# A change to a kernel

A Trainium2 kernel in raw Bass. Each change is traced through the code before it is run; then its result is given, and at the end why.

## The reference

~~~python
import numpy as np
import jax
import jax.numpy as jnp
def _softmax(x, axis=-1):
    return jax.nn.softmax(x, axis=axis)
def _gelu(x):
    return jax.nn.gelu(x, approximate=True)
def _silu(x):
    return jax.nn.silu(x)
def _sigmoid(x):
    return jax.nn.sigmoid(x)
def _layernorm(x, axis=-1, eps=1e-05):
    m = jnp.mean(x, axis=axis, keepdims=True)
    v = jnp.var(x, axis=axis, keepdims=True)
    return (x - m) / jnp.sqrt(v + eps)
def _scatter_add(tgt, idx, src, axis=0):
    return tgt.at[idx].add(src)
def _segment_sum(src, seg, n):
    return jax.ops.segment_sum(src, seg, n)
kernel_name = 'mk_xattn_ffn_d1_seqx_r8_baec4b'
def setup_inputs(seed: int=0):
    np.random.seed(seed)
    _w = jnp.asarray
    def _rec_inputs():
        import jax
        import jax.numpy as jnp
        _rk = jax.random.key(seed)
        x = -0.0002928 + 1 * jax.random.normal(jax.random.fold_in(_rk, 1), (4, 256, 128), jnp.float32)
        _lenS = 256 - jax.random.randint(jax.random.fold_in(_rk, 7), (4,), 0, max(1, 256 // 4) + 1, jnp.int32)
        _lenS2 = 1601 - jax.random.randint(jax.random.fold_in(_rk, 8), (4,), 0, max(1, 1601 // 4) + 1, jnp.int32)
        _ctx_1024P = jax.random.normal(jax.random.fold_in(_rk, 11), (4, 16, 128), jnp.float32)
        _ctx_1024c = jax.random.dirichlet(jax.random.fold_in(_rk, 511), 0.3 * jnp.ones((16,), jnp.float32), (4, 1601))
        _ctx_1024t = jnp.einsum('bsk,bkd->bsd', _ctx_1024c, _ctx_1024P)
        _ctx_1024t = _ctx_1024t * jax.lax.rsqrt(jnp.mean(jnp.square(_ctx_1024t)) + 1e-12) * 0.953939
        ctx_1024 = -1.39393e-06 + 0.999914 * (_ctx_1024t + 0.3 * jax.random.normal(jax.random.fold_in(_rk, 611), (4, 1601, 128), jnp.float32))
        return (x, ctx_1024)
    x, ctx_1024 = _rec_inputs()
    def _L0_xattn_setup():
        import math
        import jax, jax.numpy as jnp
        import numpy as np
        N_HEADS = 16
        TOPK_FACTOR = 0.5
        key = jax.random.key(seed)
        ks = jax.random.split(key, 11)
        B, L, D = (2, 256, 128)
        s = 0.02
        return {'q': jax.random.normal(ks[0], (B, L, D), jnp.float32), 'k': jax.random.normal(ks[1], (B, L, D), jnp.float32), 'v': jax.random.normal(ks[2], (B, L, D), jnp.float32), 'Wq': jax.random.normal(ks[3], (D, D), jnp.float32) * s, 'bq': jnp.zeros((D,), jnp.float32), 'Wk': jax.random.normal(ks[4], (D, D), jnp.float32) * s, 'bk': jnp.zeros((D,), jnp.float32), 'Wv': jax.random.normal(ks[5], (D, D), jnp.float32) * s, 'bv': jnp.zeros((D,), jnp.float32), 'Wo': jax.random.normal(ks[6], (D, D), jnp.float32) * s, 'bo': jnp.zeros((D,), jnp.float32)}
    _L0_xattn_all = _L0_xattn_setup()
    _L0_xattn_in = {k: v for k, v in _L0_xattn_all.items() if k in ('Wq', 'bq', 'Wk', 'bk', 'Wv', 'bv', 'Wo', 'bo')}
    del _L0_xattn_all
    def _L0_ffn_setup():
        import jax, jax.numpy as jnp
        import numpy as np
        LN_EPS = 1e-12
        key = jax.random.key(seed)
        ks = jax.random.split(key, 8)
        B, S, H, I, E = (4, 256, 128, 512, 8)
        sH = 1.0 / np.sqrt(H)
        sI = 1.0 / np.sqrt(I)
        return {'hidden_states': jax.random.normal(ks[0], (B, S, H), dtype=jnp.float32), 'Wr': jax.random.uniform(ks[1], (E, H), jnp.float32, -sH, sH), 'W1': jax.random.uniform(ks[2], (E, H, I), jnp.float32, -sH, sH), 'b1': jax.random.uniform(ks[3], (E, I), jnp.float32, -sH, sH), 'Wo': jax.random.uniform(ks[4], (I, H), jnp.float32, -sI, sI), 'bo': jax.random.uniform(ks[5], (H,), jnp.float32, -sI, sI), 'gamma': jnp.ones((H,), jnp.float32), 'beta': jnp.zeros((H,), jnp.float32)}
    _L0_ffn_all = _L0_ffn_setup()
    _L0_ffn_in = {k: v for k, v in _L0_ffn_all.items() if k in ('Wr', 'W1', 'b1', 'Wo', 'bo', 'gamma', 'beta')}
    del _L0_ffn_all
    return {'x': x, 'ctx_1024': ctx_1024, 'L0_xattn_Wq': _L0_xattn_in['Wq'], 'L0_xattn_bq': _L0_xattn_in['bq'], 'L0_xattn_Wk': _L0_xattn_in['Wk'], 'L0_xattn_bk': _L0_xattn_in['bk'], 'L0_xattn_Wv': _L0_xattn_in['Wv'], 'L0_xattn_bv': _L0_xattn_in['bv'], 'L0_xattn_Wo': _L0_xattn_in['Wo'], 'L0_xattn_bo': _L0_xattn_in['bo'], 'L0_ffn_Wr': _L0_ffn_in['Wr'], 'L0_ffn_W1': _L0_ffn_in['W1'], 'L0_ffn_b1': _L0_ffn_in['b1'], 'L0_ffn_Wo': _L0_ffn_in['Wo'], 'L0_ffn_bo': _L0_ffn_in['bo'], 'L0_ffn_gamma': _L0_ffn_in['gamma'], 'L0_ffn_beta': _L0_ffn_in['beta']}
def reference(x, ctx_1024, L0_xattn_Wq, L0_xattn_bq, L0_xattn_Wk, L0_xattn_bk, L0_xattn_Wv, L0_xattn_bv, L0_xattn_Wo, L0_xattn_bo, L0_ffn_Wr, L0_ffn_W1, L0_ffn_b1, L0_ffn_Wo, L0_ffn_bo, L0_ffn_gamma, L0_ffn_beta):
    import jax
    import jax.numpy as jnp
    def _L0_xattn_ref(q, k, v, Wq, bq, Wk, bk, Wv, bv, Wo, bo):
        import math
        import jax, jax.numpy as jnp
        import numpy as np
        N_HEADS = 16
        TOPK_FACTOR = 0.5
        B, Lq, D = q.shape
        Lk = k.shape[1]
        H = N_HEADS
        d_k = D // H
        Q = (q @ Wq.T + bq).reshape(B, Lq, H, d_k).transpose(0, 2, 1, 3)
        K = (k @ Wk.T + bk).reshape(B, Lk, H, d_k).transpose(0, 2, 1, 3)
        V = (v @ Wv.T + bv).reshape(B, Lk, H, d_k).transpose(0, 2, 1, 3)
        scores = jnp.einsum('bhqd,bhkd->bhqk', Q, K) / math.sqrt(d_k)
        topk = max(1, int(TOPK_FACTOR * Lk))
        topk_scores, topk_idx = jax.lax.top_k(scores, topk)
        sm = jax.nn.softmax(topk_scores, axis=-1)
        b_idx = jnp.arange(B)[:, None, None, None]
        h_idx = jnp.arange(H)[None, :, None, None]
        q_idx = jnp.arange(Lq)[None, None, :, None]
        attn = jnp.zeros_like(scores).at[b_idx, h_idx, q_idx, topk_idx].set(sm)
        ctx = jnp.einsum('bhqk,bhkd->bhqd', attn, V)
        ctx = ctx.transpose(0, 2, 1, 3).reshape(B, Lq, H * d_k)
        return ctx @ Wo.T + bo
    def _L0_ffn_ref(hidden_states, Wr, W1, b1, Wo, bo, gamma, beta):
        import jax, jax.numpy as jnp
        import numpy as np
        LN_EPS = 1e-12
        B, S, H = hidden_states.shape
        E = Wr.shape[0]
        x = hidden_states.reshape(-1, H)
        router_logits = x @ Wr.T
        expert_idx = jnp.argmax(jax.nn.softmax(router_logits, axis=-1), axis=-1)
        inter = jnp.zeros((x.shape[0], W1.shape[2]), dtype=x.dtype)
        for e in range(E):
            mask = (expert_idx == e)[:, None].astype(x.dtype)
            inter = inter + mask * jax.nn.gelu(x @ W1[e] + b1[e], approximate=False)
        y = inter @ Wo + bo + x
        mu = jnp.mean(y, axis=-1, keepdims=True)
        var = jnp.mean(jnp.square(y - mu), axis=-1, keepdims=True)
        out = (y - mu) * jax.lax.rsqrt(var + LN_EPS) * gamma + beta
        return out.reshape(B, S, H)
    x = x + _L0_xattn_ref(_layernorm(x, axis=-1), ctx_1024, ctx_1024, L0_xattn_Wq, L0_xattn_bq, L0_xattn_Wk, L0_xattn_bk, L0_xattn_Wv, L0_xattn_bv, L0_xattn_Wo, L0_xattn_bo)
    x = x + _L0_ffn_ref(_layernorm(x, axis=-1), L0_ffn_Wr, L0_ffn_W1, L0_ffn_b1, L0_ffn_Wo, L0_ffn_bo, L0_ffn_gamma, L0_ffn_beta)
    return x
_drawn_inputs = setup_inputs
def setup_inputs(seed=0):
    import zlib
    import numpy as np
    out = dict(_drawn_inputs(seed))
    spreads = {'L0_xattn_bq': (0.0, 2.0),
     'L0_xattn_bk': (0.0, 2.0),
     'L0_xattn_bv': (0.0, 0.1),
     'L0_xattn_bo': (0.0, 0.1),
     'L0_ffn_gamma': (1.0, 0.2),
     'L0_ffn_beta': (0.0, 0.1)}
    factors = {'L0_xattn_Wq': 5.948, 'L0_xattn_Wk': 5.331, 'L0_ffn_b1': 6.172, 'L0_ffn_bo': 3.989}
    for name, (base, spread) in spreads.items():
        noise = np.random.default_rng([zlib.crc32(name.encode()), seed]).standard_normal(out[name].shape)
        drawn = base * np.exp(spread * noise) if base else spread * noise
        out[name] = jnp.asarray(drawn.astype(out[name].dtype))
    for name, factor in factors.items():
        out[name] = (out[name] * factor).astype(out[name].dtype)
    return out
~~~

## The kernel

This version passes the check below. Parts that the changes do not touch are left out, as marked.

~~~python
from contextlib import ExitStack
import numpy as np
import concourse.bass as bass
from concourse import mybir
F32 = mybir.dt.float32
BF16 = mybir.dt.bfloat16
I32 = mybir.dt.int32
ALU = mybir.AluOpType
ACT = mybir.ActivationFunctionType
AX = mybir.AxisListType
P = 128
B, L, D = 4, 256, 128
NK = 1601
H, DH = 16, 8
TOPK = NK // 2
NI, NE = 512, 8
KC = 13
KR = NK - (KC - 1) * P
QT = L // P
G = 2 * QT
NG = B * H * QT // G
NT = B * H * QT
RING = 3
HR = 8
VD = DH + 1
PART = DH * 3
NSEG = 8
SEG = NK // NSEG
NV = 24
AIM = 8
LEAN = 0.2
SHIFT = 1.0
# ... lines 33 to 47 stand in the diff
        def sem(name):
            return es.enter_context(nc.semaphore(name))
        k_parts = nc.dram_tensor("k_parts", [B * H * PART, NK], BF16).ap()
        q_parts = [nc.dram_tensor(f"q_parts{g}", [B * H * PART, L], BF16).ap() for g in range(3)]
        tops = nc.dram_tensor("tops", [NG, P, G * 2], BF16).ap()
        SN, PN = RING * G * NK, KC * L
        arena = sb("arena", [P, SN + 2 * PN])
        S = arena[:, 0:SN]
        PT = [arena[:, SN + i * PN:SN + (i + 1) * PN].rearrange("p (c q) -> p c q", c=KC) for i in range(2)]
        y = [sb(f"y{i}", [P, NK]) for i in range(2)]
        drop = [sb(f"drop{i}", [P, NK], BF16) for i in range(G)]
        signs = sb("signs", [P, G, NK], mybir.dt.int8)
        kst_flat = sb("kst", [P, HR * NK], BF16)
# ... lines 61 to 66 stand in the diff
        hit = sb("hit", [P, G, NV - 1])
        pick = sb("pick", [P, 2 * G, NV - 1])
# ... lines 69 to 74 left out
        bad = sb("bad", [P, G])
        bad2 = sb("bad2", [P, G])
        badf = sb("badf", [1, 1])
        badi = sb("badi", [1, G + 1], I32)
# ... lines 79 to 94 left out
        lo, hi, mid, cnt, keep, w0, w1, w2 = (sb(n, [P, 1]) for n in ("lo", "hi", "mid", "cnt", "keep", "w0", "w1", "w2"))
# ... lines 96 to 98 left out
        ranks = sb("ranks", [P, NV - 1])
        firsts = sb("firsts", [P, NE])
        ones = sb("ones", [P, 1])
# ... lines 102 to 108 stand in the diff
        used = [0]
        def carve(n, dt=F32):
            a = arena[:, used[0]:used[0] + n]
            used[0] += n
            if dt == BF16:
                a = a.bitcast(BF16)
            return a
# ... lines 116 to 142 left out
        T = QT * P
# ... lines 144 to 160 left out
        wfs = carve(NI // P * D).rearrange("p (c d) -> p c d", c=NI // P)
        hT = [carve(NI * QT).rearrange("p (c q) -> p c q", c=NI // P) for _ in range(2)]
        assert used[0] <= G * NK
# ... lines 164 to 169 stand in the diff
            return (V_all[:, e, c * P:c * P + P] if c < 3 else
                    V_all[:, NE + e // 3, e % 3 * P:e % 3 * P + P])
# ... lines 172 to 179 left out
        s_const = sem("s_const")
# ... lines 181 to 215 left out
        s_ev = sem("s_ev")
# ... lines 217 to 221 left out
        s_badc = sem("s_badc")
        s_bad = sem("s_bad")
        s_sel = sem("s_sel")
        s_msk = sem("s_msk")
        s_x = sem("s_x")
        s_exp = sem("s_exp")
# ... lines 228 to 234 stand in the diff
        s_epk = sem("s_epk")
# ... lines 236 to 256 left out
        s_ads = sem("s_ads")
        s_st2 = sem("s_st2")
        s_sd2 = sem("s_sd2")
# ... lines 260 to 270 stand in the diff
            return ps[:, CHAIN[b], 0:T]
        def ps_up(b, c):
            return ps[:, UP[b] + c // 2, c % 2 * T:c % 2 * T + T]
        ps_down = ps[:, 7, 0:T]
        ps_mask = ps[:, 2, 0:T]
        def S_at(g, k, a=0, n=NK):
            at = (g % RING * G + k) * NK + a
# ... lines 278 to 288 left out
        def _(sp):
# ... lines 290 to 292 left out
            def stacked(n):
                if n >= HR:
                    sp.wait_ge(s_x, XN * (n - HR + 1))
# ... lines 296 to 298 left out
                for g in range(3):
                    at = slice(PART * g, PART * (g + 1))
                    sp.dma_start(kst[at, n % HR, :], k_parts[rows, :]).then_inc(s_stk, 16)
                    sp.dma_start(qst[at, n % HR, :], q_parts[g][rows, :]).then_inc(s_stk, 16)
# ... lines 303 to 313 left out
            def inputs(b):
# ... lines 315 to 319 left out
                sp.dma_start(xin[i], x[b * L:b * L + L, :].rearrange("(t p) d -> p t d", p=P)).then_inc(s_pin[i], 16)
                sp.dma_start(cx[i][:, 0:KC - 1, 0:D],
                             ctx[b * NK:b * NK + full, :].rearrange("(c p) d -> p c d", p=P)).then_inc(s_pin[i], 16)
                sp.dma_start(cx[i][0:KR, KC - 1, 0:D], ctx[b * NK + full:(b + 1) * NK, :]).then_inc(s_pin[i], 16)
# ... lines 324 to 326 left out
            for dst, src in ((ident[:], ident_in), (wq, WqT), (bkc[:], column(bk)),
                             (bvb, bv.rearrange("(a d) -> a d", a=1).broadcast_to([P, D]))):
                sp.dma_start(dst, src).then_inc(s_w, 16)
# ... lines 330 to 339 stand in the diff
                    sp.wait_ge(s_pout[b % 2], 12 * 16)
# ... lines 341 to 345 left out
                for g in range(3):
                    dst = q_parts[g][rows, :].rearrange("(r j) q -> r j q", j=3)
                    for j in range(3):
                        sp.dma_start(dst[:, j, :], qp[b % 2][g]).then_inc(s_pout[b % 2], 16)
# ... lines 350 to 352 left out
                dst = k_parts[rows, :].rearrange("(r j) k -> r j k", j=3)
                for j in range(3):
                    sp.dma_start(dst[:, j, :], kp[b % 2][j]).then_inc(s_pout[b % 2], 16)
            for i in range(2):
# ... lines 357 to 363 stand in the diff
                        sp.dma_start(V_all[:, NE + e // 3, 0:n * P].rearrange("p (e n) -> p e n", e=n),
                                     W1[e:e + n, :, 3 * P:].rearrange("e d n -> d e n")).then_inc(s_ew, 16)
                if s == NG:
                    sp.wait_ge(s_msk, G * (NG - RING + 1))
                    for b in range(B):
                        sp.dma_start(xb[b].rearrange("p (n d) -> p n d", n=QT),
                                     x[b * T:b * T + T, :].rearrange("(n p) d -> p n d", p=P)).then_inc(s_ex, 16)
# ... lines 371 to 376 stand in the diff
            for s in range(NG + 4):
                on = stages(s)
                if on[1]:
# ... lines 380 to 385 left out
            for b in range(B):
                sp.wait_ge(s_fin, b + 1)
                sp.dma_start(out[b * T:b * T + T, :].rearrange("(n p) d -> p n d", p=P),
                             ey[b].rearrange("p (n d) -> p n d", n=QT)).then_inc(s_out, 16)
            sp.wait_ge(s_out, 16 * B)
        @block.gpsimd
        def _(pool):
# ... lines 393 to 473 left out
            def settle(g):
# ... lines 475 to 509 left out
                pool.tensor_tensor(bad[:], bad[:], nxt, ALU.add).then_inc(s_badr, 1)
            pool.wait_ge(s_st0, B)
            for s in range(NG + 4):
                on = stages(s)
# ... lines 514 to 518 left out
                if s == NG:
                    pool.wait_ge(s_ex, 16 * B)
                    for h in range(B):
                        pool.tensor_tensor(xb[h].rearrange("p (n d) -> p n d", n=QT),
                                           xb[h].rearrange("p (n d) -> p n d", n=QT),
                                           bob[:].unsqueeze(1).broadcast_to([P, QT, D]), ALU.add).then_inc(s_exb, 1)
# ... lines 525 to 530 left out
                if on[2]:
                    settle(s - 2)
# ... lines 533 to 545 stand in the diff
            act.wait_ge(s_w, 16 * NW)
            for b in range(B + 1):
# ... lines 548 to 550 left out
                if b > 0:
                    act.wait_ge(s_kr, b)
                    act.activation(kp[(b - 1) % 2][1], kres, ACT.Copy).then_inc(s_k1, 1)
                if b < B:
# ... lines 555 to 559 left out
                    act.activation(kp[b % 2][0], psf[:, 0:NK], ACT.Identity, bias=bkc[:]).then_inc(s_kc, 1)
# ... lines 561 to 563 left out
                if b < B:
                    act.wait_ge(s_pxt, b + 1)
                    act.activation(xnT, ps[:, 6, 0:L], ACT.Copy).then_inc(s_pxc, 1)
            act.wait_ge(s_st0, B)
            def count(g, r, k):
                t = g * G + k
                if r == 0:
                    if k == 0 and g >= 1:
                        act.wait_ge(s_cnt[3], G * g)
                    act.wait_ge(s_ev, t + 1)
                else:
                    act.wait_ge(s_thr[r], t + 1)
                act.activation(signs[:, k, :], S_at(g, k), ACT.Sign, bias=trial[:, col(t)], scale=-1.0,
                               accum_out=sgn[r % 2][:, col(t)]).then_inc(s_cnt[r], 1)
            def weights(g, i):
# ... lines 579 to 589 stand in the diff
            def deviation(h):
                act.wait_ge(s_st1, h + 1)
                act.activation(estd[h], eag[h][:, :, 1], ACT.Sqrt, bias=eps5[:]).then_inc(s_sd1, 1)
            def normed_T(h):
                act.wait_ge(s_xt, h + 1)
                act.activation(xnT2[h], ps_chain(h), ACT.Copy).then_inc(s_xc, 1)
            def choice_T(h):
                act.wait_ge(s_ot, h + 1)
                act.activation(oneT_b[h], ps_chain(h)[0:NE, :], ACT.Copy)
                act.activation(oneT[h], ps_chain(h)[0:NE, :], ACT.Copy).then_inc(s_oc, 1)
# ... lines 600 to 606 left out
            def early_parts(s, k):
                for b in range(B - 1):
                    if (s, k) == (NG, 1):
                        heads_back(b)
                    if (s, k) == (NG, 2):
                        deviation(b)
                    if (s, k) == (NG, 3):
                        normed_T(b)
                    if (s, k) == (NG + 1, 0):
                        choice_T(b)
                if (s, k) == (NG + 3, 0):
# ... lines 618 to 634 stand in the diff
            normed_T(3)
# ... lines 636 to 640 left out
        def _(pe):
            pe.wait_ge(s_w, 16 * NW)
            def values(b, first, last, done):
# ... lines 644 to 649 left out
                for c in range(first, last):
                    m = P if c < KC - 1 else KR
                    mm = pe.matmul(ps[0:m, 4 + (c - first) // 4, (c - first) % 4 * D:(c - first) % 4 * D + D],
                                   cT[b % 2][:, c * P:c * P + m], wv, start=True, stop=True)
                mm.then_inc(done, 1)
            def keys(b, first):
                if b > 0:
                    pe.wait_ge(s_kc, b)
                for c in range(first, first + 2):
                    n = min(512, NK - 512 * c)
                    mm = pe.matmul(ps[:, c, 0:n], wk, cT[b % 2][:, 512 * c:512 * c + n], start=True, stop=True)
                if first == 2:
                    mm.then_inc(s_k, 1)
# ... lines 663 to 682 left out
            def queries(b):
# ... lines 684 to 691 left out
                for c in range(KC):
                    m = P if c < KC - 1 else KR
                    mm = pe.matmul(ps[:, 7, 0:D + 1], cx[b % 2][0:m, c, 0:D], cx[b % 2][0:m, c, :],
                                   start=(c == 0), stop=(c == KC - 1))
                mm.then_inc(s_m, 1)
                pe.wait_ge(s_pxc, b + 1)
                pe.matmul(ps[:, 6, 0:L], wq, xnT, start=True, stop=True).then_inc(s_q, 1)
# ... lines 699 to 718 left out
            def weights(g, i):
                x = g * 2 * XN + i
                h, j = i // XN, i % XN
# ... lines 722 to 729 stand in the diff
                    m = P if c < KC - 1 else KR
                    q = (c - XC * j) * L
                    pe.matmul(ps_x(x)[0:m, q:q + L], kst[0:3 * PART + 2, n % HR, c * P:c * P + m],
                              qst[0:3 * PART + 2, n % HR, :], start=True, stop=False)
                    for t in range(QT):
# ... lines 735 to 755 stand in the diff
                if k % QT == 0:
                    pe.wait_ge(s_stk, 96 * (n + 1))
                if t >= 1:
                    pe.wait_ge(s_ev, t)
                for a in range(0, NK, 512):
                    m = min(512, NK - a)
                    mm = pe.matmul(psf[:, a:a + m], qst[0:3 * PART, n % HR, k % QT * P:k % QT * P + P],
                                   kst[0:3 * PART, n % HR, a:a + m], start=True, stop=True)
                mm.then_inc(s_sc, 1)
            def heads_back(h):
                pe.wait_ge(s_hn, h + 1)
                if h == 3:
                    pe.wait_ge(s_exp, 2 * XN * NG)
                for t in range(QT):
                    mm = pe.transpose(ps_chain(h)[:, t * P:t * P + P], ecn[h][:, t * P:t * P + P], ident[:])
                mm.then_inc(s_hb, 1)
            def project(h):
                pe.wait_ge(s_hc, h + 1)
                for t in range(QT):
                    mm = pe.matmul(ps_chain(h)[:, t * P:t * P + P], ecnT[h][:, t * P:t * P + P], wo[:],
                                   start=True, stop=True)
                mm.then_inc(s_wo, 1)
            def normed_T(h):
                pe.wait_ge(s_xn, h + 1)
                for t in range(QT):
                    mm = pe.transpose(ps_chain(h)[:, t * P:t * P + P], xn2[h][:, t * P:t * P + P], ident[:])
                mm.then_inc(s_xt, 1)
            def route(h):
                pe.wait_ge(s_xc, h + 1)
                for t in range(QT):
                    mm = pe.matmul(ps_chain(h)[:, t * NE:t * NE + NE], xnT2[h][:, t * P:t * P + P], wr[:],
                                   start=True, stop=True)
                mm.then_inc(s_rt, 1)
            def choice_T(h):
                pe.wait_ge(s_one, h + 1)
                for t in range(QT):
                    mm = pe.transpose(ps_chain(h)[0:NE, t * P:t * P + P], eone[h][:, t, :], ident[:])
# ... lines 793 to 801 left out
            def up(h, e):
                if e == 0:
# ... lines 804 to 807 left out
                    if h == 2:
                        pe.wait_ge(s_exp, 2 * XN * NG)
# ... lines 810 to 817 left out
                for c in range(NI // P):
                    mm = pe.matmul(ps_up(h, c), w1_at(e, c), xm[e % 2][:, 0:T],
                                   start=False, stop=(e == NE - 1 and c % 2 == 1))
                mm.then_inc(s_xu, 1)
# ... lines 822 to 828 stand in the diff
                    for c in range(NI // P):
                        mm = pe.matmul(ps_down[:, t * P:t * P + P], hT[h][:, c, t * P:t * P + P], wfs[:, c, :],
                                       start=(c == 0), stop=(c == NI // P - 1))
                mm.then_inc(s_dn, 1)
            def early_parts(s, k):
                for b in range(B - 1):
                    if (s, k) == (NG, 0):
                        heads_back(b)
                    if (s, k) == (NG, 1):
                        project(b)
                    if (s, k) == (NG, 2):
                        normed_T(b)
                    if (s, k) == (NG, 3):
                        route(b)
                if (s, k) == (NG + 1, 0):
                    for b in range(B - 1):
                        choice_T(b)
                if s == NG + 1 and k > 0:
                    up(0, k - 1)
                if s == NG + 2:
                    up(0, 3 + k)
                if (s, k) == (NG + 3, 0):
                    up(0, 7)
# ... lines 852 to 892 stand in the diff
                    early_parts(s, 3)
# ... lines 894 to 914 left out
        def _(dve):
# ... lines 916 to 996 left out
            for b in range(B + 1):
# ... lines 998 to 1002 left out
                if b == 0:
                    dve.wait_ge(s_w, 16 * NW)
                    dve.wait_ge(s_const, 16 * NCONST)
# ... lines 1006 to 1019 left out
                if b < B:
# ... lines 1021 to 1026 stand in the diff
                t = g * G + k
                dve.wait_ge(s_cnt[3], t + 1)
                sc = S_at(g, k)
                dve.scalar_tensor_tensor(y[k % 2][:], sc, trial[:, col(t)], sc, ALU.is_le, ALU.mult)
            def candidates(k):
                dve.drain()
                for i in range(NSEG):
                    e = (i + 1) * SEG if i < NSEG - 1 else NK
                    dve.max(cand[:, k, 8 * i:8 * i + 8], y[k % 2][:, i * SEG:e])
            def order(g):
                dve.drain()
                for i in range(3):
# ... lines 1039 to 1043 left out
                    if i < 2:
# ... lines 1045 to 1047 left out
                        if i == 0:
                            dve.tensor_scalar(rank[:], rank[:], 2.0 ** 23, -2.0 ** 23, ALU.add, ALU.add)
                        dve.drain()
                dve.drain().then_inc(s_top, 1)
# ... lines 1052 to 1058 stand in the diff
                dve.tensor_tensor(w0[:], mid[:], top_s, ALU.max)
                dve.drain()
                dve.tensor_tensor(hi[:], hi[:], mid[:], ALU.add)
# ... lines 1062 to 1064 left out
                with dve.Fori(0, BISECT):
                    dve.tensor_tensor(mid[:], lo[:], hi[:], ALU.add)
# ... lines 1067 to 1073 stand in the diff
                    dve.tensor_scalar(w0[:], keep[:], 1.0, BIG, ALU.subtract, ALU.mult)
                    dve.tensor_tensor(w1[:], keep[:], mid[:], ALU.mult)
# ... lines 1076 to 1081 left out
                    dve.drain()
                    dve.tensor_tensor(hi[:], hi[:], w2[:], ALU.min)
# ... lines 1084 to 1114 stand in the diff
                for t in range(QT):
                    ins = dve.tensor_tensor(ecn[h][:, t * P:t * P + P].rearrange("p (a d) -> p a d", d=DH),
# ... lines 1117 to 1160 left out
            def add_up(h):
                dve.wait_ge(s_ads, 2 * h + 2)
                dve.wait_ge(s_dn, h + 1)
                dve.tensor_tensor(ey[h], ps_down, xnb[h], ALU.add)
                dve.drain()
# ... lines 1166 to 1171 stand in the diff
                    q = slice(t * P, t * P + P)
# ... lines 1173 to 1179 stand in the diff
                for b in range(B - 1):
                    if (s, k) == (NG, 0):
                        divide(b)
                    if (s, k) == (NG, 1):
                        residual(b)
                    if (s, k) == (NG, 2):
                        norm(b)
                    if (s, k) == (NG + 1, 0):
                        choose(b)
                if s == NG + 1 and k > 0:
                    tokens(0, k - 1)
                if s == NG + 2:
                    tokens(0, 3 + k)
                if (s, k) == (NG + 3, 0):
                    tokens(0, 7)
# ... lines 1195 to 1202 stand in the diff
                dve.drain()
# ... lines 1204 to 1211 stand in the diff
                rows = dve.value_load(badi[0:1, G:G + 1], min_val=0, max_val=G * MOST)
# ... lines 1213 to 1224 left out
            def mask(g, k):
                if g >= 1:
                    dve.wait_ge(s_x, (2 * (g - 1) + k // QT + 1) * XN)
                dve.tensor_scalar(drop[k][:], S_at(g, k), thr[:, col(g * G + k)], -BIG,
                                  ALU.is_lt, ALU.mult).then_inc(s_msk, 1)
            for s in range(NG + 4):
# ... lines 1231 to 1244 stand in the diff
                    mask(s - 3, 2)
                    mask(s - 3, 3)
# ... lines 1247 to 1268 stand in the diff
                    highest(s)
# ... lines 1270 to 1294 left out
def kernel(**inputs):
# ... lines 1296 to 1300 left out
    arrays = {
# ... lines 1302 to 1311 left out
        "ident": np.eye(P, dtype=np.float32),
        "blocks": (head_of[:, None] == head_of[None, :]).astype(np.float32),
# ... lines 1314 to 1319 stand in the diff
    for name in arrays:
        arrays[name] = np.ascontiguousarray(arrays[name])
# ... lines 1322 to 1326 left out
~~~

## The check

Each version is built for the chip and then run in the instruction-level simulator with its race detector on. The run must end, and the outputs must be finite and agree with the reference within bounds. A version can fail by a data race, a semaphore race, a deadlock, NaN or inf, wrong values, a read of memory that it has not written, or a refusal by the build. The simulator fills memory that was never written with NaN and refuses most reads of bytes that still belong to an earlier tile.

## Change 1, to the kernel above

~~~diff
--- before.py
+++ after.py
@@ -33,15 +33,16 @@
 SLOPE = 1.0 / (2 * NK * 0.4)
 STIFF0, STIFF1 = 400.0, 600.0
 AIMED = float(NK - 2 * (TOPK - AIM))
-XC = 4
-XN = 4
+XC = 2
+XN = 7
+XB = 3
 BISECT = 48
 BIG = 1e30
 LOST = 1024.0
 MOST = P * (int(LOST) + 1)
 QSCALE = float(1.0 / np.sqrt(DH))
 def build(nc, x, ctx, ctxT, WqT, bq, WkT, bk, WvT, bv, WoT, bo, WrT, W1, b1, Wf, bf, gamma, beta,
-          ident_in, blocks_in, heads_in, ranks_in, firsts_in, picks_in, out):
+          ident_in, blocks_in, heads_in, ranks_in, firsts_in, adds_in, picks_in, out):
     with ExitStack() as es:
         def sb(name, shape, dt=F32):
             return es.enter_context(nc.sbuf_tensor(name, shape, dt))
@@ -61,6 +62,8 @@
         kst = kst_flat[:].rearrange("p (a k) -> p a k", a=HR)
         qst = sb("qst", [P, HR, L], BF16)
         V_all = sb("V_all", [P, KC, B * H * VD])
+        parts = [sb(f"parts{i}", [P, L]) for i in range(2)]
+        adds = sb("adds", [P, VD])
         heads_q = sb("heads_q", [P, NG * G * VD])
         cand = sb("cand", [P, G, NSEG * 8])
         top = sb("top", [P, G, NV])
@@ -102,7 +105,7 @@
         wo = sb("wo", [P, D])
         wr = sb("wr", [P, NE])
         bqc, bkc = sb("bqc", [P, 1]), sb("bkc", [P, 1])
-        bob, bfb, gab, beb = (sb(n, [P, D]) for n in ("bob", "bfb", "gab", "beb"))
+        bob = sb("bob", [P, D])
         eps5, eps12 = sb("eps5", [P, 1]), sb("eps12", [P, 1])
         ps = es.enter_context(nc.psum_tensor("ps", [P, 8, 512], F32))
         psf = ps[:].rearrange("p a b -> p (a b)")
@@ -164,6 +167,7 @@
         carve_from(1)
         hT += [carve(NI * QT).rearrange("p (c q) -> p c q", c=NI // P) for _ in range(2)]
         xnb, x1b, ey = (each(T) for _ in range(3))
+        bfb, gab, beb = (carve(D) for _ in range(3))
         assert used[0] <= 2 * G * NK
         assert NE + (NE + 2) // 3 < KC and NI == 4 * P and B == 4 and 3 * P <= (B - 1) * H * VD
         def w1_at(e, c):
@@ -228,7 +232,11 @@
         s_tw = sem("s_tw")
         s_tst = sem("s_tst")
         s_tld = sem("s_tld")
+        s_pz = sem("s_pz")
+        s_late = sem("s_late")
         s_av = sem("s_av")
+        s_pt = sem("s_pt")
+        s_cb = sem("s_cb")
         s_ao = sem("s_ao")
         s_ex = sem("s_ex")
         s_ew = sem("s_ew")
@@ -260,11 +268,13 @@
         s_fin = sem("s_fin")
         s_out = sem("s_out")
         NW = 6
-        NCONST = 11
-        ps_heads = ps[:, 3, P:P + G * VD]
-        ps_bad = ps[0:1, 7, 0:G]
+        NCONST = 9
+        ps_parts = ps[:, 7, 0:L]
+        ps_heads = ps[:, 7, L:L + QT * VD]
         def ps_x(x):
-            return psf[:, (4 + x % 2 * 2) * 512:(6 + x % 2 * 2) * 512]
+            return ps[:, 4 + x % XB, :]
+        def ps_bad(g):
+            return ps_x(g * 2 * XN)[0:1, 0:G]
         CHAIN = [0, 1, 2, 6]
         UP = [0, 0, 4, 0]
         def ps_chain(b):
@@ -330,10 +340,9 @@
             for dst, src in ((bqc[:], column(bq)), (blocks, blocks_in), (heads1[:], heads_in)):
                 sp.dma_start(dst, src).then_inc(s_const, 16)
             inputs(1)
-            for dst, src in ((ranks, ranks_in), (firsts, firsts_in), (wo, WoT), (wr, WrT)):
+            for dst, src in ((ranks, ranks_in), (firsts, firsts_in), (adds, adds_in), (wo, WoT), (wr, WrT)):
                 sp.dma_start(dst[:, :], src).then_inc(s_const, 16)
-            for dst, src in ((bob, bo), (bfb, bf), (gab, gamma), (beb, beta)):
-                sp.dma_start(dst[:, :], src.rearrange("(a d) -> a d", a=1).broadcast_to([P, D])).then_inc(s_const, 16)
+            sp.dma_start(bob[:], bo.rearrange("(a d) -> a d", a=1).broadcast_to([P, D])).then_inc(s_const, 16)
             for b in range(B):
                 rows = slice(b * H * PART, (b + 1) * H * PART)
                 if b >= 2:
@@ -357,7 +366,7 @@
                 sp.wait_ge(s_pout[i], 12 * 16 * (B // 2))
             def epilogue_loads(s):
                 if s == NG - 1:
-                    sp.wait_ge(s_av, NT // B * (B - 1))
+                    sp.wait_ge(s_av, NT // QT // B * (B - 1))
                     sp.dma_start(V_all[:, 0:NE, 0:3 * P], W1[:, :, 0:3 * P].rearrange("e d n -> d e n")).then_inc(s_ew, 16)
                     for e in range(0, NE, 3):
                         n = min(3, NE - e)
@@ -371,6 +380,10 @@
                     sp.dma_start(b1s[0:NE, :], b1).then_inc(s_ew, 16)
                     sp.wait_ge(s_x, 2 * XN * (NG - 2))
                     sp.dma_start(picks, picks_in).then_inc(s_epk, 16)
+                if s == NG + 2:
+                    sp.wait_ge(s_msk, NT)
+                    for dst, src in ((bfb, bf), (gab, gamma), (beb, beta)):
+                        sp.dma_start(dst, src.rearrange("(a d) -> a d", a=1).broadcast_to([P, D])).then_inc(s_late, 16)
                 if s == NG + 1:
                     sp.wait_ge(s_msk, G * (NG - RING + 2))
                     sp.dma_start(wfs, Wf.rearrange("(c p) d -> p c d", p=P)).then_inc(s_ew, 16)
@@ -533,13 +546,13 @@
                 if s == NG:
                     pool.wait_ge(s_epk, 16)
                     pool.tensor_copy(picks_b, picks).then_inc(s_epb, 1)
-            pool.wait_ge(s_msk, NT)
+            pool.wait_ge(s_late, 48)
             for h in range(B):
                 pool.wait_ge(s_xn, h + 1)
                 for dst, src, vec in ((xnb, xn2, bfb), (x1b, x1, beb)):
                     pool.tensor_tensor(dst[h].rearrange("p (n d) -> p n d", n=QT),
                                        src[h].rearrange("p (n d) -> p n d", n=QT),
-                                       vec[:].unsqueeze(1).broadcast_to([P, QT, D]), ALU.add).then_inc(s_ads, 1)
+                                       vec.unsqueeze(1).broadcast_to([P, QT, D]), ALU.add).then_inc(s_ads, 1)
         @block.scalar
         def _(act):
             act.wait_ge(s_cset1, 1)
@@ -579,11 +592,21 @@
                 x = g * 2 * XN + i
                 h, j = i // XN, i % XN
                 if j == 0 and g >= 1:
-                    act.wait_ge(s_av, (g - 1) * G + (h + 1) * QT)
+                    act.wait_ge(s_av, (g - 1) * 2 + h + 1)
                 act.wait_ge(s_x, x + 1)
                 n, m = (XC, P) if j < XN - 1 else (KC - XC * j, KR)
                 act.activation(PT[h][0:m, XC * j:XC * j + n, :],
                                ps_x(x)[0:m, 0:n * L].rearrange("p (c q) -> p c q", c=n), ACT.Exp).then_inc(s_exp, 1)
+            def copy_parts(g, h):
+                n = g * 2 + h
+                act.wait_ge(s_av, n + 1)
+                if n >= 2:
+                    act.wait_ge(s_cb, n - 1)
+                act.activation(parts[h][:], ps_parts, ACT.Copy).then_inc(s_pt, 1)
+            def heads_out(g, h):
+                n = g * 2 + h
+                act.wait_ge(s_cb, n + 1)
+                act.activation(heads_q[:, n * QT * VD:(n + 1) * QT * VD], ps_heads, ACT.Copy).then_inc(s_ao, 1)
             def heads_back(h):
                 act.wait_ge(s_hb, h + 1)
                 act.activation(ecnT[h], ps_chain(h), ACT.Copy).then_inc(s_hc, 1)
@@ -618,17 +641,43 @@
                     gelu(0)
             for s in range(NG + 4):
                 on = stages(s)
-                if on[1]:
-                    for k in range(G):
-                        count(s - 1, 0, k)
-                for i in range(2 * XN):
+                def counts(r, h):
+                    if on[1]:
+                        for k in range(h * QT, h * QT + QT):
+                            count(s - 1, r, k)
+                def exps(first, last):
                     if on[3]:
-                        weights(s - 3, i)
-                    if on[1] and i < 6:
-                        count(s - 1, 1 + i // 2, i % 2 * 2)
-                        count(s - 1, 1 + i // 2, i % 2 * 2 + 1)
-                    if s >= NG and i % 2 == 1:
-                        early_parts(s, i // 2)
+                        for i in range(first, last):
+                            weights(s - 3, i)
+                counts(0, 0)
+                if on[4]:
+                    copy_parts(s - 4, 1)
+                counts(0, 1)
+                counts(1, 0)
+                if on[4]:
+                    heads_out(s - 4, 1)
+                counts(1, 1)
+                exps(0, 3)
+                counts(2, 0)
+                exps(3, 6)
+                if s >= NG:
+                    early_parts(s, 0)
+                counts(2, 1)
+                exps(6, 9)
+                if s >= NG:
+                    early_parts(s, 1)
+                counts(3, 0)
+                exps(9, 12)
+                if on[3]:
+                    copy_parts(s - 3, 0)
+                if s >= NG:
+                    early_parts(s, 2)
+                counts(3, 1)
+                exps(12, 14)
+                if on[3]:
+                    heads_out(s - 3, 0)
+                if s >= NG:
+                    early_parts(s, 3)
             heads_back(3)
             deviation(3)
             last_deviation(0)
@@ -722,8 +771,8 @@
                 n = g * 2 + h
                 if i == 0:
                     pe.wait_ge(s_tld, 64 * (g + 1))
-                if x >= 2:
-                    pe.wait_ge(s_exp, x - 1)
+                if x >= XB:
+                    pe.wait_ge(s_exp, x - XB + 1)
                 if j == 0:
                     pe.wait_ge(s_msk, (n + 1) * QT)
                 for c in range(XC * j, min(XC * j + XC, KC)):
@@ -735,21 +784,31 @@
                         mm = pe.matmul(ps_x(x)[0:m, q + t * P:q + t * P + P], drop[h * QT + t][:, c * P:c * P + m],
                                        ident_b[:], start=False, stop=(t == QT - 1))
                 mm.then_inc(s_x, 1)
-            def head(g, k):
-                h = k // QT
+            def values_of(g, h):
                 n = g * 2 + h
                 pe.wait_ge(s_exp, (n + 1) * XN)
-                if k == 0 and g >= 1:
-                    pe.wait_ge(s_ao, g)
+                if n >= 1:
+                    pe.wait_ge(s_ao, n)
+                else:
+                    pe.wait_ge(s_pz, 1)
                 for c in range(KC):
                     m = P if c < KC - 1 else KR
-                    mm = pe.matmul(ps_heads[:, k * VD:k * VD + VD], PT[h][0:m, c, k % QT * P:k % QT * P + P],
-                                   V_all[0:m, c, n * VD:n * VD + VD],
-                                   start=(c == 0), stop=(c == KC - 1))
+                    at = c % 4 * 32
+                    mm = pe.matmul(ps_parts[at:at + VD, :], V_all[0:m, c, n * VD:n * VD + VD], PT[h][0:m, c, :],
+                                   start=(c < 4), stop=(c >= KC - 4))
                 mm.then_inc(s_av, 1)
+            def add_parts(g, h):
+                n = g * 2 + h
+                pe.wait_ge(s_pt, n + 1)
+                for t in range(QT):
+                    mm = pe.matmul(ps_heads[:, t * VD:t * VD + VD], parts[h][:, t * P:t * P + P], adds[:],
+                                   start=True, stop=True)
+                mm.then_inc(s_cb, 1)
             def marks(g):
                 pe.wait_ge(s_badr, g + 1)
-                pe.matmul(ps_bad, ones[:], bad[:], start=True, stop=True).then_inc(s_badc, 1)
+                if g >= 1:
+                    pe.wait_ge(s_exp, g * 2 * XN - XB + 1)
+                pe.matmul(ps_bad(g), ones[:], bad[:], start=True, stop=True).then_inc(s_badc, 1)
             def scores(s, k):
                 t = s * G + k
                 n = s * 2 + k // QT
@@ -822,7 +881,7 @@
             def down(h):
                 pe.wait_ge(s_gl, NI // P * (h + 1))
                 if h == 0:
-                    pe.wait_ge(s_exp, 2 * XN * NG)
+                    pe.wait_ge(s_ao, 2 * NG)
                 else:
                     pe.wait_ge(s_st2, h)
                 for t in range(QT):
@@ -852,41 +911,36 @@
             scores(0, 0)
             for s in range(NG + 4):
                 on = stages(s)
-                if s == NG:
-                    pe.wait_ge(s_ev, NT)
+                def exps(first, last):
+                    if on[3]:
+                        for i in range(first, last):
+                            weights(s - 3, i)
+                if on[4]:
+                    values_of(s - 4, 1)
+                if on[0]:
+                    scores(s, 1)
+                if on[4]:
+                    add_parts(s - 4, 1)
                 if on[3]:
                     marks(s - 3)
-                if on[4]:
-                    head(s - 4, 2)
-                if on[3]:
-                    weights(s - 3, 0)
-                if on[4]:
-                    head(s - 4, 3)
-                if on[3]:
-                    weights(s - 3, 1)
-                if on[0]:
-                    scores(s, 1)
+                exps(0, 6)
                 if s >= NG:
                     early_parts(s, 0)
-                if on[3]:
-                    weights(s - 3, 2)
-                    weights(s - 3, 3)
                 if on[0]:
                     scores(s, 2)
+                exps(6, 9)
                 if s >= NG:
                     early_parts(s, 1)
                 if on[3]:
-                    head(s - 3, 0)
-                    head(s - 3, 1)
-                    weights(s - 3, 4)
-                    weights(s - 3, 5)
+                    values_of(s - 3, 0)
                 if on[0]:
                     scores(s, 3)
+                exps(9, 12)
+                if on[3]:
+                    add_parts(s - 3, 0)
                 if s >= NG:
                     early_parts(s, 2)
-                if on[3]:
-                    weights(s - 3, 6)
-                    weights(s - 3, 7)
+                exps(12, 14)
                 if on[5]:
                     scores(s + 1, 0)
                 if s >= NG:
@@ -1021,6 +1075,7 @@
                     query_parts(b)
                 if b > 0:
                     search_starts(b - 1)
+            dve.memset(ps_parts, 0.0).then_inc(s_pz, 1)
             for i in range(2):
                 dve.wait_ge(s_pout[i], 12 * 16 * (B // 2))
             def select(g, k):
@@ -1052,7 +1107,7 @@
             def bisect(g, k):
                 sc = S_dyn(g, k)
                 top_s = nmax[:, col_dyn(g, k)]
-                dve.tensor_scalar(y[1][:], sc, 1.0, None, ALU.mult, ALU.min, accum_out=lo[:])
+                dve.tensor_scalar(y[0][:], sc, 1.0, None, ALU.mult, ALU.min, accum_out=lo[:])
                 dve.tensor_scalar(mid[:], top_s, -1.0, None, ALU.mult)
                 dve.drain()
                 dve.tensor_tensor(hi[:], mid[:], lo[:], ALU.subtract)
@@ -1067,7 +1122,7 @@
                     dve.drain()
                     dve.tensor_scalar(mid[:], mid[:], 0.5, None, ALU.mult)
                     dve.drain()
-                    dve.tensor_scalar(y[1][:], sc, mid[:], None, ALU.is_ge, ALU.add, accum_out=cnt[:])
+                    dve.tensor_scalar(y[0][:], sc, mid[:], None, ALU.is_ge, ALU.add, accum_out=cnt[:])
                     dve.drain()
                     dve.tensor_scalar(keep[:], cnt[:], TOPK - 0.5, None, ALU.is_ge)
                     dve.drain()
@@ -1084,31 +1139,28 @@
                     dve.drain()
             def break_tie(g, k, above, under):
                 sc = S_dyn(g, k)
-                dve.tensor_scalar(y[1][:], sc, hi[:], None, above, ALU.add, accum_out=cnt[:])
+                dve.tensor_scalar(y[0][:], sc, hi[:], None, above, ALU.add, accum_out=cnt[:])
                 dve.drain()
                 dve.tensor_scalar(keep[:], cnt[:], -1.0, float(TOPK), ALU.mult, ALU.add)
-                dve.tensor_scalar(y[1][:], sc, lo[:], 0.5, ALU.is_ge, ALU.mult)
-                dve.drain()
-                dve.scalar_tensor_tensor(y[1][:], sc, hi[:], y[1][:], under, ALU.mult)
-                dve.drain()
-                dve.tensor_tensor_scan(y[1][:], y[1][:], y[1][:], 0.0, ALU.add, ALU.add)
-                dve.drain()
-                dve.tensor_scalar(y[1][:], y[1][:], keep[:], -BIG, ALU.is_gt, ALU.mult)
-                dve.drain()
-                dve.scalar_tensor_tensor(y[1][:], sc, hi[:], y[1][:], under, ALU.mult)
-                dve.drain()
-                dve.tensor_tensor(sc, sc, y[1][:], ALU.add)
+                dve.tensor_scalar(y[0][:], sc, lo[:], 0.5, ALU.is_ge, ALU.mult)
+                dve.drain()
+                dve.scalar_tensor_tensor(y[0][:], sc, hi[:], y[0][:], under, ALU.mult)
+                dve.drain()
+                dve.tensor_tensor_scan(y[0][:], y[0][:], y[0][:], 0.0, ALU.add, ALU.add)
+                dve.drain()
+                dve.tensor_scalar(y[0][:], y[0][:], keep[:], -BIG, ALU.is_gt, ALU.mult)
+                dve.drain()
+                dve.scalar_tensor_tensor(y[0][:], sc, hi[:], y[0][:], under, ALU.mult)
+                dve.drain()
+                dve.tensor_tensor(sc, sc, y[0][:], ALU.add)
                 dve.tensor_copy(thr[:, col_dyn(g, k)], lo[:])
                 dve.drain()
-            def heads_out(g):
-                dve.wait_ge(s_av, G * (g + 1))
-                dve.tensor_copy(heads_q[:, g * G * VD:(g + 1) * G * VD], ps_heads).then_inc(s_ao, 1)
             def by_tile(a):
                 return a.rearrange("p (n d) -> p n d", d=D)
             def divide(h):
                 a = h * H * QT
                 dve.drain()
-                dve.wait_ge(s_ao, NG // B * (h + 1))
+                dve.wait_ge(s_ao, 2 * NG // B * (h + 1))
                 hq = heads_q[:, a * VD:(a + H * QT) * VD].rearrange("p (a t d) -> p t a d", t=QT, d=VD)
                 dve.reciprocal(rz[h].rearrange("p (t a) -> p t a", t=QT), hq[:, :, :, DH])
                 dve.drain()
@@ -1166,6 +1218,8 @@
                 statistics(ey, h).then_inc(s_st2, 1)
             def finish(h):
                 dve.wait_ge(s_sd2, h + 1)
+                if h == 0:
+                    dve.wait_ge(s_late, 48)
                 dve.reciprocal(estd[h], estd[h])
                 dve.drain()
                 for t in range(QT):
@@ -1173,7 +1227,7 @@
                     dve.tensor_scalar(ey[h][:, q], ey[h][:, q], eag[h][:, t, 0:1], estd[h][:, t:t + 1],
                                       ALU.subtract, ALU.mult)
                 dve.drain()
-                dve.tensor_tensor(by_tile(ey[h]), by_tile(ey[h]), gab[:].unsqueeze(1).broadcast_to([P, QT, D]), ALU.mult)
+                dve.tensor_tensor(by_tile(ey[h]), by_tile(ey[h]), gab.unsqueeze(1).broadcast_to([P, QT, D]), ALU.mult)
                 dve.drain()
                 dve.tensor_tensor(ey[h], ey[h], x1b[h], ALU.add).then_inc(s_fin, 1)
             def early_parts(s, k):
@@ -1195,8 +1249,6 @@
             def evict(s, k):
                 t = s * G + k
                 dve.wait_ge(s_sc, t + 1)
-                if k == 2 and s >= 3:
-                    dve.wait_ge(s_av, (s - 3) * G + 2)
                 dve.tensor_scalar(S_at(s, k), psf[:, 0:NK], shift[:, col(t)], None,
                                   ALU.add, ALU.max, accum_out=mx[:, s % 2, col(k)]).then_inc(s_ev, 1)
             def highest(s):
@@ -1204,8 +1256,8 @@
                 dve.tensor_scalar(nmax[:, col(s * G, G)], mx[:, s % 2, :], -1.0, None, ALU.mult).then_inc(s_nm, 1)
             def verify(g):
                 dve.wait_ge(s_badc, g + 1)
-                dve.tensor_copy(badi[:, 0:G], ps_bad)
-                dve.tensor_reduce(badf[:], ps_bad, AX.X, ALU.add)
+                dve.tensor_copy(badi[:, 0:G], ps_bad(g))
+                dve.tensor_reduce(badf[:], ps_bad(g), AX.X, ALU.add)
                 dve.drain()
                 dve.tensor_copy(badi[:, G:G + 1], badf[:])
                 dve.drain()
@@ -1231,38 +1283,37 @@
                 on = stages(s)
                 if on[2]:
                     select(s - 2, 0)
+                    candidates(0)
+                if on[0]:
+                    evict(s, 0)
+                if on[2]:
+                    select(s - 2, 1)
                 if on[3]:
                     verify(s - 3)
                     mask(s - 3, 0)
                     mask(s - 3, 1)
                 if on[2]:
-                    candidates(0)
-                if on[4]:
-                    heads_out(s - 4)
-                if on[0]:
-                    evict(s, 0)
+                    candidates(1)
                 if on[3]:
                     mask(s - 3, 2)
                     mask(s - 3, 3)
+                if on[0]:
+                    evict(s, 1)
                 if s >= NG:
                     early_parts(s, 0)
                 if on[2]:
-                    select(s - 2, 1)
-                    candidates(1)
+                    select(s - 2, 2)
+                    candidates(2)
                 if on[0]:
-                    evict(s, 1)
+                    evict(s, 2)
                 if s >= NG:
                     early_parts(s, 1)
                 if on[2]:
-                    select(s - 2, 2)
-                    candidates(2)
                     select(s - 2, 3)
-                if on[0]:
-                    evict(s, 2)
+                    candidates(3)
                 if s >= NG:
                     early_parts(s, 2)
                 if on[2]:
-                    candidates(3)
                     order(s - 2)
                 if on[0]:
                     evict(s, 3)
@@ -1314,6 +1365,7 @@
         "heads": (head_of[:, None] == np.arange(H)[None, :]).astype(np.float32),
         "ranks": np.tile(np.arange(1, NV, dtype=np.float32), (P, 1)),
         "firsts": np.tile(np.arange(NE, 0, -1, dtype=np.float32), (P, 1)),
+        "adds": np.tile(np.eye(32, VD, dtype=np.float32), (4, 1)),
         "picks": np.repeat(np.eye(NE, dtype=np.float32), P, axis=1),
     }
     args = []
~~~

### Trace

1. Hunks in order.
 - Constants: XC 4→2, XN 4→7, new XB=3; new input `adds_in`.
 - SBUF: `parts` x2 and `adds` added; `bfb, gab, beb` move from own tensors into the arena.
 - New semaphores s_pz, s_late, s_pt, s_cb; NCONST 11→9.
 - PSUM: `ps_parts` bank 7 columns 0:256, `ps_heads` bank 7 columns 256:274 (was bank 3), `ps_x` banks 4,5,6 in turn, `ps_bad(g)` inside `ps_x(14g)`.
 - SP: constant loads, s_av count at NG-1, new late loads at NG+2.
 - Pool: waits s_late, not s_msk.
 - ACT: s_av count, `copy_parts`, `heads_out`, new order.
 - PE: `values_of`, `add_parts`, `marks`, waits by XB, `down` wait, new order.
 - DVE: memset of `ps_parts`, y[1]→y[0] in the repair, `heads_out` removed, waits in `divide`/`finish`, evict wait removed, new order.
 - Host: "adds".

2. Chunks. j=0..5 takes c=2j,2j+1 with m=128; j=6 takes `range(12, min(14, 13))`, one chunk, and ACT has n=13-12=1, m=KR=65. Two chunks of 256 columns fill one 512-column bank. Does the second chunk's `start=True` hurt the first? It clears bits for the bank, but the first chunk's transposes are already issued and never accumulate again. Both data sets stand.

3. `ps_x` reuse. Weight x reuses the bank of x-3, whose exp makes s_exp reach x-2; the wait is `x - XB + 1` = x-2. For x=3, it is 1: exp 0. `marks(g)` writes the bank of 14g, last read by exp 14g-3, and waits 14g-2. The next writer is weight 14g, which waits `s_msk >= (2g+1)*2`; masks 0 and 1 of g stand after `verify(g)` on DVE, so the reads of `ps_bad(g)` are over. For g=0 the bank's prologue readers precede, on DVE, the order that leads to s_badr.

4. `values_of` flags. Quadrant 0 takes c=0,4,8,12; quadrants 1,2,3 take 1,5,9 / 2,6,10 / 3,7,11. `start=(c < 4)` opens each once, `stop=(c >= 9)` closes at 12,9,10,11. The four groups share bank 7 but differ in quadrant; the Trainium skill (PSUM) makes the zero region bank × written quadrants, so no start clears a neighbour's sums. Output starts at partitions 0,32,64,96 with 9 rows, legal column tiles. Shapes: stationary [m,9], moving [m,256], out [9,256], all fp32.

5. Rows 9..31 of each quadrant are read by `copy_parts` over all 128 partitions. Who writes them? `dve.memset(ps_parts, 0.0)` with s_pz; n=0 waits s_pz, and the inactive partitions keep their data. Later writes in columns 0:256 touch only nine rows per quadrant until `down`. `adds` is eye(32,9) tiled four times, so rows 9..31 multiply zero by zero and the four partial sums add. No NaN from there.

6. Is that memset ordered after the prologue's use of bank 7, such as `ps[:, 7, 0:D + 1]`? It follows `search_starts(3)` on DVE. The readers of that bank are left out; the printed names suggest a chain through the moment matrix to the starts. It remains unseen, without a printed fault.

7. Bank 7 handshake, n=0,1,2,63. values_of(n) waits s_ao≥n, meaning heads n-1 copied out. copy_parts(n) waits s_av≥n+1, and for n≥2 s_cb≥n-1, which is add_parts(n-2), the last reader of parts[h]. add_parts(n) waits s_pt≥n+1, so PE does not write bank 7 while ACT reads columns 0:256. heads_out(n) waits s_cb≥n+1. PE and ACT thus alternate strictly. add_parts' start clears bits after the sums have been copied. n=63 runs at s=35 through on[4].

8. heads_q: old column (g*4+h*2+t)*9, new n*18+t*9 with n=2g+h: equal. `divide(h)` waits 2*32//4*(h+1)=16(h+1), sixteen heads per batch. V_all reload waits 128//2//4*3=48 heads, batches 0..2, 432 columns, covering the 384 overwritten. PT reuse: ACT waits (g-1)*2+h+1, right for one increment per head.

9. Stage s on PE against ACT. PE: values_of(s-4,1) needs the 14 exps and heads_out(s-4,0), both late in ACT's previous stage. ACT's counts(0,0) need evictions of s-1, already made; then copy_parts(s-4,1) meets s_av. add_parts, marks(s-3) (s_badr from settle at s-1) follow. Weights 0..5: weight 3 needs exp 0, weight 5 needs exp 2, all in exps(0,3), after count rounds 0 and 1 that keep their old sequence. Weight 6 needs exp 3; weight 8 needs exp 5. values_of(s-3,0) needs exp 6, within exps(6,9), whose weights are issued; its s_ao≥2(s-3) is heads_out(s-4,1). Weights 9..11 need exps up to 8. add_parts(s-3,0) waits copy_parts, which ACT reaches after exp 11, weights already issued. Weight 13 needs exp 10. No cycle.

10. DVE against PE. evict(s,0) has scores(s,0) from the stage before; PE's scores(s,1) waits it. verify(s-3) waits marks, which needs ACT's copy only. Masks 2,3 precede evict(s,1), and PE's scores(s,2) waits that; weight 7 waits s_msk 4g+4, met. evict(s,2), select 3, order lead to settle; PE's scores(s,3) needs evict(s,2). The threshold work of Pool is partly left out, but its order of requests is unchanged.

11. Early parts. s=32: PE heads_back waits DVE divide, which needs s_ao 48, long met. project waits ACT's copy after exps(6,9), issued before. deviation on ACT comes before exps(12,14), so PE's normed_T ahead of weight 12 is fed. route waits ACT normed_T after exp 13, issued. s=33 and 34 pair the same way; up(0,7) at s=35 stands after add_parts(31,1).

12. Removed waits. PE's `s_ev, NT` before the chain: heads_back writes banks 0..2 only after s_hn, from divide, which DVE issues after evict(31,3) and a drain. The evict wait on s_av guarded bank 3 from heads, which left that bank. heads_back(3) in bank 6 and up(2) in 4,5 still wait s_exp 2*XN*NG. down(0) in bank 7 waits s_ao 64.

13. y. select(1) fills y[1], then verify may run before candidates(1); the repair now uses y[0], whose candidates(0) came earlier on DVE. select(2) rewrites y[0] afterwards. Every use of y[1] in bisect and break_tie is changed, so y[1] survives.

14. Late vectors. Region from 6404: hT 2048, three each(T) 3072, 384 more gives 11908 ≤ 12808. They lie in ring slot 1, last owner g=31; SP waits `s_msk, NT`. 3×16=48 is the final total for Pool and for `finish(0)`. Pool's xnb writes inherit the mask order through it. Were they needed earlier? Only xnb, x1b and finish use them.

15. NCONST: 3+5+1=9. `adds` reaches PE after DVE's s_const wait through s_pz. Key order in arrays matches the argument order. SBUF grows by 2048+36-1536=548 bytes; the full total cannot be formed.

16. Weighing: no fault in printed lines. The riskiest access is the full-height read of `ps_parts`, closed by the memset with `pe.wait_ge(s_pz, 1)` and the s_av/s_pt/s_cb/s_ao ring. Residual risk lies in the unseen prologue use of bank 7 and in space. A pass is forecast.

Verdict before the run: it passes the check (chance of passing: 85 in 100).

### Result

The version produced NaN or inf.

~~~text
NonfiniteError: arena has 24 nonfinite elements, 0.146484375%
~~~

## Trying a fix

The message reports 24 nonfinite elements in a view of `arena`; 24 at 0.146484375% gives 16384, or 128 × 128. Likely that is one slice of `rz[h]` in `divide`, broadcast to [P, H, DH], with three reciprocals repeated over eight columns each. `S_at` places group g in slot `g % RING`, with RING = 3, so groups s and s-3 share a slot. The change runs `evict(s, 0)` before `verify(s - 3)` and `mask(s - 3, 0)`. Tile 0's mask then compares scores of group s with thresholds of s-3, and may drop a whole row, leaving a zero denominator. All of it is on DVE, so nothing races. Repair must mask tile 0 before evicting. Because `scores(s, 1)` waits for that eviction and `verify` waits for `marks`, PE must also issue `marks(s - 3)` before `scores(s, 1)`; moving the eviction alone deadlocks.

~~~diff
--- before.py
+++ after.py
@@ -918,10 +918,10 @@
                 if on[4]:
                     values_of(s - 4, 1)
+                if on[3]:
+                    marks(s - 3)
                 if on[0]:
                     scores(s, 1)
                 if on[4]:
                     add_parts(s - 4, 1)
-                if on[3]:
-                    marks(s - 3)
                 exps(0, 6)
                 if s >= NG:
@@ -1285,6 +1285,4 @@
                     select(s - 2, 0)
                     candidates(0)
-                if on[0]:
-                    evict(s, 0)
                 if on[2]:
                     select(s - 2, 1)
@@ -1293,4 +1291,6 @@
                     mask(s - 3, 0)
                     mask(s - 3, 1)
+                if on[0]:
+                    evict(s, 0)
                 if on[2]:
                     candidates(1)
~~~

Every tile of group s-3 is now checked, repaired and masked before its slot is overwritten. `marks(s - 3)` needs settling and exponentials of the previous stage, neither of which needs `scores(s, 1)`, so the new order closes no cycle. Counts and space stay the same. The remaining risk is a second fault in the value sums, bank 7 or the epilogue that the early failure hid, since the run may have stopped before those results were compared. Chance of passing: 86 in 100.

The patched version failed with a data race.

~~~text
RaceCondition: Single-core race (core 0)
WRITE(arena) without proper synchronization with prior op READ(arena) which is DVE instruction #258, but this WRITE is only synchronized with DVE instructions through #257.
Prior Instruction I-13361 : DVE TensorScalarPtr out=[dt.bfloat16@drop0_set:[[1601, 128], [1, 1601]]] in=[dt.float32@arena_set:[[25868, 128], [1, 1601]], dt.float32@thr_set:[[128, 128], [1, 1]], -1000000000000000000000000000000] op0=AluOpType.is_lt reverse0=False op1=AluOpType.mult reverse1=False apply_transpose=False is_tensor_scalar_addr=False is_scalar_tensor_tensor=False is_tensor_tensor_scan=False negate_second_output=False  update:S[s_msk]++1
[cut]
~~~

### A second try, on top of the first

The first fault no longer shows, but the first patch fell short: it ordered the two operations without putting a drain between them. The message names a TensorScalarPtr that reads `arena`, writes `drop0` and updates `s_msk`: `mask(g, 0)`, DVE instruction #258. The writer is cut, but the patched order points to `evict(s, 0)`, three groups later in the same slot. Only `mask(s - 3, 1)` stands between them, and the last drain before them, in `verify`, fits synchronization through #257. In the kernel above, `candidates(0)`, which opens with `dve.drain()`, stood between these masks and the eviction. The repair has to supply such a drain or a wait; putting the eviction behind `candidates(1)` uses its `dve.drain()` and adds no instruction. Tiles 1, 2 and 3 already have one between mask and evict.

~~~diff
--- before.py
+++ after.py
@@ -1291,8 +1291,8 @@
                     mask(s - 3, 0)
                     mask(s - 3, 1)
+                if on[2]:
+                    candidates(1)
                 if on[0]:
                     evict(s, 0)
-                if on[2]:
-                    candidates(1)
                 if on[3]:
                     mask(s - 3, 2)
~~~

The drain that opens `candidates(1)` finishes the read by `mask(s - 3, 0)` before the slot is written. Whenever a stage both masks and evicts, it also runs candidates, so the drain is always there. `candidates(1)` waits on no other engine, so PE's wait for the eviction is still met. Semaphore totals and space are unchanged. What remains is a hidden fault in the epilogue, whose results neither run reached in full. Chance of passing: 86 in 100.

The patched version passed the check.

The passing run confirms that the mask-then-evict order with a drain between satisfies the check. It was not run on a chip. The patch cures both faults and keeps the rest of the change. It gives up evicting tile 0 ahead of `verify` and two masks, and on PE issuing `scores(s, 1)` ahead of `marks(s - 3)`. That the 24 elements come from rows dropped whole remains an inference, since no run shows the path from the wrong mask to them. The first try's "so nothing races" is too broad: its own run shows that DVE order alone does not prevent a race. No run tested the PE hunk alone.

## Why change 1 failed

The deciding rule comes from the indexing: a slot of the three-slot ring may be rewritten only after its old owner's last read. Before the change, masks 0 and 1 stood ahead of `evict(s, 0)`, and `candidates(0)` opened with a drain between them. The change broke this at k=0 for s=3 to 31.

The first patched run gives a second rule: a DVE write over bytes that an earlier DVE instruction reads needs a drain or a wait between them in this check. Order in the queue alone is not accepted.

A chip would also use the wrong scores in the failing version, since the order there is DVE program order; not run there.

The trace in hindsight. Step 10 went wrong. It followed "Masks 2,3 precede evict(s,1)" and took `evict(s,0)` only as something `scores(s,1)` waits for. It never asked which bytes that eviction writes. Step 12 discussed the removed `s_av` wait, but not the moved call. No step evaluated `g % RING` for s and s-3, although step 14 used the same ring to name the last owner of slot 1.

With s=3, `S_at(3, 0)` and `S_at(0, 0)` are the same columns. The race detector stayed quiet on the failing version because the drains in `verify` stand between the eviction and the mask: the accesses were ordered, only in the wrong order. The order restored without a drain was reported.

Step 16's "no fault in printed lines" is therefore false. Step 10 is also false where it says that `marks` "needs ACT's copy only": `marks(g)` waits for `s_badr` and, for g of 1 or more, for `s_exp`, and in the failing version it stands behind `scores(s, 1)` on PE, which waits for `evict(s, 0)`.

To carry over. When a change reorders calls on one engine around a ring buffer, compute the slot of each moved read or write and check that the old owner's last read comes earlier in that engine's program than the new owner's first write, with a drain or a wait between the two. A race detector reports a missing drain, but it does not reveal accesses that are properly separated and stand in the wrong order.
